# A change to a kernel

A Trainium2 kernel in Tile for eight cores. Each change is traced through the code before it is run; then its result is given, and at the end why.

## The inputs

From the reference program:

~~~python
kernel_name = 'mk_cond_seq_d1_seqx_r2_88543b'
~~~

The reference program's inputs, by name, type and shape, before any split over the cores:

~~~text
x: bfloat16 [4, 1024, 512]
cond_1024: bfloat16 [4, 512]
L0_cond_ln_g: bfloat16 [512]
L0_cond_ln_b: bfloat16 [512]
L0_cond_Wg: bfloat16 [512, 512]
L0_cond_bg: bfloat16 [512]
L0_cond_Wb: bfloat16 [512, 512]
L0_cond_bb: bfloat16 [512]
L0_cond_Wqkv: bfloat16 [1536, 512]
L0_cond_bqkv: bfloat16 [1536]
L0_cond_Wp: bfloat16 [512, 512]
L0_cond_bp: bfloat16 [512]
L0_cond_W1: bfloat16 [2048, 512]
L0_cond_b1: bfloat16 [2048]
L0_cond_W2: bfloat16 [512, 2048]
L0_cond_b2: bfloat16 [512]
~~~

## The kernel

This version passes the check below. Lines that stand in the diff are not repeated here, as marked.

~~~python
import concourse.bass as bass
import concourse.tile as tile
from concourse import mybir
from concourse.libnrt import (
    PhysicalAddress,
    get_dma_mask_from_physical,
    logical_to_physical_core_id,
)
from concourse.masks import make_identity
BF = mybir.dt.bfloat16
F32 = mybir.dt.float32
ACTF = mybir.ActivationFunctionType
# ... lines 13 to 21 stand in the diff
        "cond_1024": (("core_a", "core_b"), None),
    }
def _peer(arm, rank):
    lg = arm.logical - arm.logical % 8 + rank
    phys = logical_to_physical_core_id(lg, arm.node_id_4)
    pa = PhysicalAddress.from_phys(phys, node_id=arm.node_id_4)
    mask = get_dma_mask_from_physical(arm.pa.phys, phys)
# ... lines 29 to 37 stand in the diff
        tc.sbuf_pool(name="work", bufs=2) as wp,
        tc.psum_pool(name="ps_s", bufs=2) as ps_s,
# ... lines 40 to 315 stand in the diff
~~~

## The check

Each version is built for the chip and then run in the instruction-level simulator with its race detector on. The run must end, and the outputs must be finite and agree with the reference within bounds. A version can fail by a data race, a semaphore race, a deadlock, NaN or inf, wrong values, a read of memory that it has not written, or a refusal by the build. The simulator fills memory that was never written with NaN and refuses most reads of bytes that still belong to an earlier tile. Tile gives a tile its slot at its first write; tiles of one tag take their slots in the order in which the code first writes them, while other ready work may be reordered; a deadlock over slots is found when the kernel is built.

## Change 1, to the kernel above

~~~diff
--- before.py
+++ after.py
@@ -13,9 +13,12 @@
 ALU = mybir.AluOpType
 POOL = mybir.EngineType.Pool
 SP = mybir.EngineType.SP
+PE = mybir.EngineType.PE
+ACT = mybir.EngineType.Activation
+DVE = mybir.EngineType.DVE
 EPS = 1e-5
 SHIFT = 64.0
-QTILES = ((0, 3), (3, 1))
+INV = 1.0 / 512.0 ** 0.5
 def input_shard_spec():
     return {
         "x": (("core_a", "core_b"), "hbm", None),
@@ -29,9 +32,6 @@
     return pa.pnc, pa.rid, mask
 def kernel(tc, ins, outs):
     nc = tc.nc
-    x, cond = ins["x"], ins["cond_1024"]
-    out = outs[0]
-    W = lambda n: ins["L0_cond_" + n]
     with (
         tc.sbuf_pool(name="const", bufs=1) as cp,
         tc.sbuf_pool(name="pbuf", bufs=6) as pp,
@@ -40,276 +40,446 @@
         tc.psum_pool(name="ps_o", bufs=1) as ps_o,
         tc.psum_pool(name="ps_m", bufs=1) as ps_m,
     ):
-        KV = [cp.tile([128, 512 + 4 * 132], BF, name=f"kv{g}") for g in range(4)]
-        KVr = [cp.tile([128, 512 + 4 * 132], BF, name=f"kvr{g}") for g in range(4)]
-        rx = [cp.tile([128, 7, 512], BF, name=f"rx{t}") for t in range(4)]
-        yt = [cp.tile([128, 512], BF, name=f"y{t}") for t in range(4)]
+        k = _Kernel()
+        k.tc, k.nc, k.ins, k.out = tc, nc, ins, outs[0]
+        k.cp, k.pp, k.wp, k.ps_s, k.ps_o, k.ps_m = cp, pp, wp, ps_s, ps_o, ps_m
+        k.KV = [[cp.tile([128, 512 + 4 * 132], BF, name=f"kv{s}{g}") for g in range(4)] for s in range(2)]
+        k.rx = [cp.tile([128, 7, 512], BF, name=f"rx{t}") for t in range(3)]
+        k.rx3 = [cp.tile([128, 7, 256], BF, name=f"rx3{t}") for t in range(2)]
+        k.y = [cp.tile([128, 512], BF, name=f"y{t}") for t in range(3)]
+        k.y3 = [cp.tile([128, 256], BF, name=f"y3{t}") for t in range(2)]
         with tc.collective(
             replica_groups=[list(range(8))],
-            shared_outs=[t[:] for t in KVr] + [t[:] for t in rx],
-            sems=8,
+            shared_outs=[t[:] for t in k.KV[1] + k.rx + k.rx3],
+            sems=9,
         ) as cc:
-            _body(tc, ins, out, cc, cp, pp, wp, ps_s, ps_o, ps_m, KV, KVr, rx, yt)
-def _body(tc, ins, out, cc, cp, pp, wp, ps_s, ps_o, ps_m, KV, KVr, rx, yt):
-    nc = tc.nc
-    x, cond = ins["x"], ins["cond_1024"]
-    W = lambda n: ins["L0_cond_" + n]
-    wg = cp.tile([128, 4, 512], BF, name="wg")
-    wb = cp.tile([128, 4, 512], BF, name="wb")
-    wp_n = cp.tile([128, 4, 512], BF, name="wp_n")
-    wq_n = cp.tile([128, 4, 3, 512], BF, name="wq_n")
-    xs = cp.tile([128, 4, 512], BF, name="xs")
-    condb = cp.tile([128, 512], BF, name="condb")
-    vecs = cp.tile([4, 4 * 128 + 384], BF, name="vecs")
-    bpb = cp.tile([128, 512], BF, name="bpb")
-    xr = x[0, :, :].rearrange("(t p) d -> p t d", p=128)
-    wqr = W("Wqkv")[:, :].rearrange("(t p c) d -> p t c d", t=4, c=3)
-    nat = lambda n: W(n)[:, :].rearrange("(t p) d -> p t d", p=128)
-    nc.sync.dma_start(out=condb[:], in_=cond[0:1, :].partition_broadcast(128) if hasattr(cond[0:1, :], "partition_broadcast") else cond[0:1, :].to_broadcast([128, 512]))
-    nc.scalar.dma_start(out=wg[:], in_=nat("Wg"))
-    nc.sync.dma_start(out=xs[:, 0:2, :], in_=xr[:, 0:2, :])
-    nc.sync.dma_start(out=xs[:, 2:4, :], in_=xr[:, 2:4, :])
-    nc.scalar.dma_start(out=wq_n[:, 0, :, :], in_=wqr[:, 0, :, :])
-    for i, n in enumerate(("ln_g", "ln_b", "bg", "bb")):
-        nc.gpsimd.dma_start(out=vecs[:, i * 128:(i + 1) * 128], in_=W(n)[:].rearrange("(t p) -> t p", t=4))
-    nc.gpsimd.dma_start(out=vecs[:, 512:896], in_=W("bqkv")[:].rearrange("(t p) -> t p", t=4))
-    nc.sync.dma_start(out=wb[:], in_=nat("Wb"))
-    for g in range(1, 4):
-        nc.sync.dma_start(out=wq_n[:, g, :, :], in_=wqr[:, g, :, :])
-    nc.sync.dma_start(out=wp_n[:], in_=nat("Wp"))
-    bp1 = W("bp")[:].rearrange("(o d) -> o d", o=1)
-    nc.sync.dma_start(out=bpb[:], in_=bp1.partition_broadcast(128) if hasattr(bp1, "partition_broadcast") else bp1.to_broadcast([128, 512]))
-    ident = cp.tile([128, 128], BF, name="ident")
-    make_identity(nc, ident[:])
-    ident4 = ident[0:4, 0:4]
-    identf = cp.tile([128, 128], F32, name="identf")
-    nc.gpsimd.tensor_copy(out=identf[:], in_=ident[:])
-    onesf = cp.tile([128, 128], F32, name="onesf")
-    nc.gpsimd.memset(onesf[:], 1.0)
-    for g in range(4):
-        vv = KV[g][:, 512:].rearrange("p (t h e) -> p t h e", t=4, h=4)
-        nc.gpsimd.memset(vv[:, :, :, 32:33], 1.0)
-    vps = ps_m.tile([128, 1024], BF, name="vps", tag="m")
-    for i in range(4):
-        nc.tensor.transpose(vps[:, i * 4:(i + 1) * 4], vecs[:, i * 128:(i + 1) * 128], ident4)
-    bq3 = vecs[:, 512:896].rearrange("t (p c) -> t p c", c=3)
-    for c in range(3):
-        nc.tensor.transpose(vps[:, 16 + c * 4:20 + c * 4], bq3[:, :, c], ident4)
-    vT = cp.tile([128, 28], F32, name="vT")
-    nc.vector.tensor_copy(out=vT[:], in_=vps[:, 0:28])
-    lng, lnb, bg, bb = (vT[:, i * 4:(i + 1) * 4] for i in range(4))
-    bq, bv = vT[:, 16:20], vT[:, 24:28]
-    gam = cp.tile([128, 4], F32, name="gam")
-    bet = cp.tile([128, 4], F32, name="bet")
-    for src, dst in ((wg, gam), (wb, bet)):
-        for t in range(4):
-            junk = wp.tile([128, 512], BF, name="junk")
-            nc.vector.scalar_tensor_tensor(
-                out=junk[:], in0=src[:, t, :], scalar=1.0, in1=condb[:],
-                op0=ALU.mult, op1=ALU.mult, accum_out=dst[:, t:t + 1])
-    A = cp.tile([128, 4], F32, name="A")
-    C = cp.tile([128, 4], F32, name="C")
-    Cb = cp.tile([128, 4], BF, name="Cb")
-    nc.vector.tensor_add(out=gam[:], in0=gam[:], in1=bg)
-    nc.vector.tensor_mul(out=A[:], in0=gam[:], in1=lng)
-    nc.vector.tensor_add(out=bet[:], in0=bet[:], in1=bb)
-    nc.vector.tensor_mul(out=C[:], in0=gam[:], in1=lnb)
-    nc.vector.tensor_add(out=C[:], in0=C[:], in1=bet[:])
-    nc.vector.tensor_copy(out=Cb[:], in_=C[:])
-    epst = cp.tile([128, 1], F32, name="epst")
-    nc.vector.memset(epst[:], EPS)
-    mv = cp.tile([128, 4, 2], F32, name="mv")
-    for t in range(4):
-        st = wp.tile([128, 6], F32, name="st")
-        nc.vector.bn_stats(out=st[:], in_=xs[:, t, :])
-        nc.vector.bn_aggr(out=mv[:, t, :], in_=st[:])
-    lnv = cp.tile([128, 4], F32, name="lnv")
-    rstd = cp.tile([128, 4], F32, name="rstd")
-    nc.scalar.activation(lnv[:], mv[:, :, 1], ACTF.Ln, bias=epst[:])
-    nc.scalar.activation(rstd[:], lnv[:], ACTF.Exp, scale=-0.5)
-    xh = cp.tile([128, 4, 512], BF, name="xh")
-    for t in range(4):
-        nc.vector.tensor_scalar(out=xh[:, t, :], in0=xs[:, t, :], scalar1=mv[:, t, 0:1],
-                                scalar2=rstd[:, t:t + 1], op0=ALU.subtract, op1=ALU.mult)
-    hT = cp.tile([128, 4, 512], BF, name="hT")
-    for k in range(4):
-        tp = ps_s.tile([128, 3072], BF, name="tp", tag="s")
-        for t in range(4):
-            nc.tensor.transpose(tp[:, t * 128:(t + 1) * 128], xh[:, t, k * 128:(k + 1) * 128], ident[:])
-        nc.vector.tensor_scalar(out=hT[:, k, :], in0=tp[:, 0:512], scalar1=A[:, k:k + 1],
-                                scalar2=None, op0=ALU.mult)
-    wT = cp.tile([128, 4, 3, 4, 128], BF, name="wT")
-    qT = cp.tile([128, 4, 512], BF, name="qT")
-    qb = cp.tile([128, 4], F32, name="qb")
-    vb = cp.tile([128, 4], F32, name="vb")
-    def make_wT(g):
+            k.cc = cc
+            with tc.manual_schedule(engines={PE, ACT, DVE, POOL}):
+                k.head()
+                k.main()
+class _Kernel:
+    def W(self, n):
+        return self.ins["L0_cond_" + n]
+    def head(self):
+        tc, nc, cp, wp = self.tc, self.nc, self.cp, self.wp
+        W = self.W
+        x, cond = self.ins["x"], self.ins["cond_1024"]
+        wg = cp.tile([128, 4, 512], BF, name="wg")
+        wb = cp.tile([128, 4, 512], BF, name="wb")
+        wp_n = self.wp_n = cp.tile([128, 4, 512], BF, name="wp_n")
+        wq_n = self.wq_n = cp.tile([128, 4, 3, 512], BF, name="wq_n")
+        xs = self.xs = cp.tile([128, 4, 512], BF, name="xs")
+        condb = cp.tile([128, 512], BF, name="condb")
+        vecs = cp.tile([4, 4 * 128 + 384], BF, name="vecs")
+        bpb = self.bpb = cp.tile([128, 512], BF, name="bpb")
+        xr = x[0, :, :].rearrange("(t p) d -> p t d", p=128)
+        wqr = W("Wqkv")[:, :].rearrange("(t p c) d -> p t c d", t=4, c=3)
+        nat = lambda n: W(n)[:, :].rearrange("(t p) d -> p t d", p=128)
+        v4 = lambda n: W(n)[:].rearrange("(t p) -> t p", t=4)
+        nc.scalar.dma_start(out=condb[:], in_=cond[0:1, :].partition_broadcast(128))
+        nc.scalar.dma_start(out=wg[:], in_=nat("Wg"))
+        nc.scalar.dma_start(out=wq_n[:, 0, :, :], in_=wqr[:, 0, :, :])
+        nc.sync.dma_start(out=xs[:, 0:2, :], in_=xr[:, 0:2, :])
+        nc.sync.dma_start(out=xs[:, 2:4, :], in_=xr[:, 2:4, :])
+        for i, n in enumerate(("ln_g", "bg", "ln_b", "bb")):
+            nc.sync.dma_start(out=vecs[:, i * 128:(i + 1) * 128], in_=v4(n))
+        nc.sync.dma_start(out=vecs[:, 512:896], in_=v4("bqkv"))
+        nc.sync.dma_start(out=wb[:], in_=nat("Wb"))
+        for g in range(1, 4):
+            nc.sync.dma_start(out=wq_n[:, g, :, :], in_=wqr[:, g, :, :])
+        nc.sync.dma_start(out=wp_n[:], in_=nat("Wp"))
+        nc.sync.dma_start(out=bpb[:], in_=W("bp")[:].rearrange("(o d) -> o d", o=1).partition_broadcast(128))
+        zer = cp.tile([128, 512], BF, name="zer")
+        nc.vector.memset(zer[:], 0.0)
+        ident = self.ident = cp.tile([128, 128], BF, name="ident")
+        make_identity(nc, ident[:])
+        ident4 = ident[0:4, 0:4]
+        ones1 = self.ones1 = cp.tile([1, 128], BF, name="ones1")
+        nc.vector.memset(ones1[:], 1.0)
+        epst = cp.tile([128, 1], F32, name="epst")
+        nc.vector.memset(epst[:], EPS)
+        for g in range(4):
+            vv = self.KV[0][g][:, 512:].rearrange("p (t h e) -> p t h e", t=4, h=4)
+            nc.vector.memset(vv[:, :, :, 32:33], 1.0)
+        nhalf = self.nhalf = cp.tile([128, 4], F32, name="nhalf")
+        nc.vector.memset(nhalf[:], -0.5)
+        warm = cp.tile([128, 1], F32, name="warm")
+        nc.scalar.activation(warm[:], epst[:], ACTF.Exp)
+        wps = self.ps_o.tile([128, 512], F32, name="wps", tag="o")
+        def busy(n):
+            for _ in range(n):
+                nc.tensor.matmul(wps[:], lhsT=zer[:, 0:128], rhs=zer[:], start=True, stop=True, skip_group_check=True)
+        wT = self.wT = cp.tile([128, 4, 3, 4, 128], BF, name="wT")
+        hT = self.hT = cp.tile([128, 4, 512], BF, name="hT")
+        self.qT = cp.tile([128, 4, 512], BF, name="qT")
+        self.qb = cp.tile([128, 4], F32, name="qb")
+        self.vb = cp.tile([128, 4], F32, name="vb")
+        gam = cp.tile([128, 4], F32, name="gam")
+        bet = cp.tile([128, 4], F32, name="bet")
+        A = self.A = cp.tile([128, 4], F32, name="A")
+        C = self.C = cp.tile([128, 4], F32, name="C")
+        Cb = self.Cb = cp.tile([128, 4], BF, name="Cb")
+        mv = cp.tile([128, 4, 2], F32, name="mv")
+        rstd = cp.tile([128, 4], F32, name="rstd")
+        xh = cp.tile([128, 4, 512], BF, name="xh")
+        gm = cp.tile([128, 8, 512], BF, name="gm")
+        vT = cp.tile([128, 28], F32, name="vT")
+        lng, bg, lnb, bb = (vT[:, i * 4:(i + 1) * 4] for i in range(4))
+        self.bq, self.bv = vT[:, 16:20], vT[:, 24:28]
+        def accum(i, src, dst):
+            jk = wp.tile([128, 512], BF, name="jk", tag="jk")
+            nc.scalar.activation(jk[:], src, ACTF.Copy, accum_out=dst)
+        tw = self.ps_s.tile([128, 3, 1024], BF, name="tw", tag="s")
+        busy(8)
+        for c in (1, 0, 2):
+            for k in range(4):
+                nc.tensor.transpose(tw[:, c, k * 128:(k + 1) * 128], wq_n[:, 0, c, k * 128:(k + 1) * 128], ident[:])
+        vps = self.ps_m.tile([128, 1024], BF, name="vps", tag="m")
+        for i in range(4):
+            nc.tensor.transpose(vps[:, i * 4:(i + 1) * 4], vecs[:, i * 128:(i + 1) * 128], ident4)
+        bq3 = vecs[:, 512:896].rearrange("t (p c) -> t p c", c=3)
         for c in range(3):
-            tp = ps_m.tile([128, 1024], BF, name="wtp", tag="m")
+            nc.tensor.transpose(vps[:, 16 + c * 4:20 + c * 4], bq3[:, :, c], ident4)
+        busy(5)
+        for t in (0, 1):
+            nc.gpsimd.tensor_mul(out=gm[:, t, :], in0=wg[:, t, :], in1=condb[:])
+        for t in range(4):
+            st = wp.tile([128, 6], F32, name="st", tag="st")
+            nc.vector.bn_stats(out=st[:], in_=xs[:, t, :])
+            nc.vector.bn_aggr(out=mv[:, t, :], in_=st[:])
+        ve = cp.tile([128, 4], F32, name="ve")
+        nc.vector.tensor_scalar(out=ve[:], in0=mv[:, :, 1], scalar1=EPS, scalar2=None, op0=ALU.add)
+        nc.gpsimd.tensor_tensor(out=rstd[:], in0=ve[:], in1=nhalf[:], op=ALU.pow)
+        for t in (2, 3):
+            nc.vector.tensor_mul(out=gm[:, t, :], in0=wg[:, t, :], in1=condb[:])
+        nc.vector.tensor_copy(out=vT[:], in_=vps[:, 0:28])
+        for t in range(4):
+            nc.gpsimd.tensor_mul(out=gm[:, 4 + t, :], in0=wb[:, t, :], in1=condb[:])
+        accum(0, gm[:, 0, :], gam[:, 0:1])
+        nc.scalar.activation(wT[:, 0, 1, :, :], tw[:, 1, 0:512], ACTF.Copy)
+        accum(1, gm[:, 1, :], gam[:, 1:2])
+        nc.scalar.activation(wT[:, 0, 0, :, :], tw[:, 0, 0:512], ACTF.Copy)
+        accum(2, gm[:, 2, :], gam[:, 2:3])
+        accum(3, gm[:, 3, :], gam[:, 3:4])
+        nc.scalar.activation(wT[:, 0, 2, :, :], tw[:, 2, 0:512], ACTF.Copy)
+        for t in range(4):
+            nc.vector.tensor_scalar(out=xh[:, t, :], in0=xs[:, t, :], scalar1=mv[:, t, 0:1],
+                                    scalar2=rstd[:, t:t + 1], op0=ALU.subtract, op1=ALU.mult)
+            if t == 2:
+                nc.vector.tensor_add(out=gam[:], in0=gam[:], in1=bg)
+                nc.vector.tensor_mul(out=A[:], in0=gam[:], in1=lng)
+        th = self.ps_s.tile([128, 3, 2, 512], BF, name="th", tag="s")
+        for t in range(4):
             for k in range(4):
-                nc.tensor.transpose(tp[:, k * 128:(k + 1) * 128], wq_n[:, g, c, k * 128:(k + 1) * 128], ident[:])
-            nc.vector.tensor_copy(out=wT[:, g, c, :, :], in_=tp[:, 0:512])
-    def project(g):
-        bps = ps_m.tile([128, 512], F32, name="bps", tag="m")
+                nc.tensor.transpose(th[:, k // 2, k % 2, t * 128:(t + 1) * 128], xh[:, t, k * 128:(k + 1) * 128], ident[:])
+        for k in range(4):
+            if k % 2 == 0:
+                nc.vector.tensor_scalar(out=hT[:, k, :], in0=th[:, k // 2, k % 2, :], scalar1=A[:, k:k + 1],
+                                        scalar2=None, op0=ALU.mult)
+            else:
+                nc.scalar.activation(hT[:, k, :], th[:, k // 2, k % 2, :], ACTF.Copy, scale=A[:, k:k + 1])
+        tv = self.ps_m.tile([128, 2, 512], BF, name="tv", tag="m")
+        for i, c in enumerate((1, 0)):
+            for k in range(4):
+                nc.tensor.transpose(tv[:, i, k * 128:(k + 1) * 128], wq_n[:, 1, c, k * 128:(k + 1) * 128], ident[:])
+        pj = self.ps_s.tile([128, 3, 512], F32, name="pj0", tag="s")
+        for k in range(4):
+            nc.tensor.matmul(pj[:, 0, :], lhsT=wT[:, 0, 1, k, :], rhs=hT[:, k, :], start=(k == 0), stop=(k == 3))
+        for t in range(4):
+            accum(4 + t, gm[:, 4 + t, :], bet[:, t:t + 1])
+        nc.vector.tensor_copy(out=self.KV[0][0][:, 0:512], in_=pj[:, 0, :])
+        for k in range(4):
+            nc.tensor.matmul(pj[:, 1, :], lhsT=wT[:, 0, 0, k, :], rhs=hT[:, k, :], start=(k == 0), stop=(k == 3))
+        nc.vector.tensor_add(out=bet[:], in0=bet[:], in1=bb)
+        nc.vector.tensor_mul(out=C[:], in0=gam[:], in1=lnb)
+        nc.vector.tensor_add(out=C[:], in0=C[:], in1=bet[:])
+        nc.vector.tensor_copy(out=Cb[:], in_=C[:])
+        for i, c in enumerate((1, 0)):
+            nc.scalar.activation(wT[:, 1, c, :, :], tv[:, i, :], ACTF.Copy)
+        b = self.ps_o.tile([128, 512], F32, name="b0", tag="o")
+        self.bias_mm(0, b)
+        nc.vector.tensor_scalar(out=self.qT[:, 0, :], in0=pj[:, 1, :], scalar1=self.qb[:, 0:1], scalar2=None, op0=ALU.add)
+        for t in range(4):
+            for k in range(4):
+                nc.tensor.matmul(pj[:, 2, t * 128:(t + 1) * 128], lhsT=hT[:, k, t * 128:(t + 1) * 128],
+                                 rhs=wT[:, 0, 2, k, :], start=(t == 0 and k == 0), stop=(k == 3), skip_group_check=True)
+        self.v_evac(0, pj[:, 2, :])
+        scr = nc.dram_tensor("ac_scr", [2, 512], F32)
+        self.Abc = cp.tile([128, 512], F32, name="Abc")
+        self.Cbc = cp.tile([128, 512], F32, name="Cbc")
+        for i, (v, dst) in enumerate(((A, self.Abc), (C, self.Cbc))):
+            nc.sync.dma_start(out=scr[i, :].rearrange("(k p) -> p k", p=128), in_=v[:])
+            nc.sync.dma_start(out=dst[:], in_=scr[i:i + 1, :].partition_broadcast(128))
+    def bias_mm(self, g, b):
+        nc = self.nc
         for i, c in enumerate((0, 2)):
             for k in range(4):
-                nc.tensor.matmul(bps[:, i:i + 1], lhsT=wT[:, g, c, k, :], rhs=Cb[:, k:k + 1],
+                nc.tensor.matmul(b[:, i:i + 1], lhsT=self.wT[:, g, c, k, :], rhs=self.Cb[:, k:k + 1],
                                  start=(i == 0 and k == 0), stop=(k == 3), skip_group_check=True)
-        nc.vector.tensor_add(out=qb[:, g:g + 1], in0=bps[:, 0:1], in1=bq[:, g:g + 1])
-        nc.vector.tensor_add(out=vb[:, g:g + 1], in0=bps[:, 1:2], in1=bv[:, g:g + 1])
-        for c in (1, 0):
-            pj = ps_m.tile([128, 512], F32, name="pj", tag="m")
-            for k in range(4):
-                nc.tensor.matmul(pj[:], lhsT=wT[:, g, c, k, :], rhs=hT[:, k, :], start=(k == 0), stop=(k == 3))
-            if c == 0:
-                nc.vector.tensor_scalar(out=qT[:, g, :], in0=pj[:], scalar1=qb[:, g:g + 1], scalar2=None, op0=ALU.add)
+        nc.vector.tensor_add(out=self.qb[:, g:g + 1], in0=b[:, 0:1], in1=self.bq[:, g:g + 1])
+        nc.vector.tensor_scalar(out=self.vb[:, g:g + 1], in0=b[:, 1:2], scalar1=self.bv[:, g:g + 1], scalar2=INV,
+                                op0=ALU.add, op1=ALU.mult)
+    def v_evac(self, g, ps):
+        nc, cc = self.nc, self.cc
+        vv = self.KV[0][g][:, 512:].rearrange("p (t h e) -> p t h e", t=4, h=4)
+        nc.vector.tensor_copy(out=vv[:, :, :, 0:32], in_=ps.rearrange("p (t h e) -> p t h e", t=4, h=4))
+        for arm in self.tc.SwitchCoreId([POOL]):
+            pid, rid, mask = _peer(arm, (arm.logical % 8) ^ 1)
+            cc.remote_dma(self.KV[1][g][:], self.KV[0][g][:], remote_sem=cc.sems[g], pid=pid, routing_id=rid,
+                          dma_engine_mask=mask)
+        cc.wait_inc(cc.sems[g], 16, acquire=[self.KV[1][g][:]])
+    def wT_piece(self, g, c):
+        nc = self.nc
+        m = self.ps_m.tile([128, 1024], BF, name="wtp", tag="m")
+        for k in range(4):
+            nc.tensor.transpose(m[:, k * 128:(k + 1) * 128], self.wq_n[:, g, c, k * 128:(k + 1) * 128], self.ident[:])
+        nc.vector.tensor_copy(out=self.wT[:, g, c, :, :], in_=m[:, 0:512])
+    def wpT_piece(self, c):
+        nc = self.nc
+        m = self.ps_m.tile([128, 1024], BF, name="wptp", tag="m")
+        for d in range(4):
+            nc.tensor.transpose(m[:, d * 128:(d + 1) * 128], self.wp_n[:, d, c * 128:(c + 1) * 128], self.ident[:])
+        nc.vector.tensor_copy(out=self.wpT[:, c, :], in_=m[:, 0:512])
+    def bias_piece(self, g):
+        self.bias_mm(g, self.ps_m.tile([128, 512], F32, name="bps", tag="m"))
+    def proj_pieces(self, g, c):
+        nc, st = self.nc, {}
+        def piece(k):
+            if k == 0:
+                st["m"] = self.ps_m.tile([128, 512], F32, name="pj", tag="m")
+            m = st["m"]
+            if c < 2:
+                nc.tensor.matmul(m[:], lhsT=self.wT[:, g, c, k, :], rhs=self.hT[:, k, :], start=(k == 0), stop=(k == 3))
             else:
-                nc.vector.tensor_copy(out=KV[g][:, 0:512], in_=pj[:])
-        pv = ps_m.tile([128, 512], F32, name="pvj", tag="m")
-        for t in range(4):
-            for k in range(4):
-                nc.tensor.matmul(pv[:, t * 128:(t + 1) * 128], lhsT=hT[:, k, t * 128:(t + 1) * 128],
-                                 rhs=wT[:, g, 2, k, :], start=(t == 0 and k == 0), stop=(k == 3), skip_group_check=True)
-        vv = KV[g][:, 512:].rearrange("p (t h e) -> p t h e", t=4, h=4)
-        nc.vector.tensor_copy(out=vv[:, :, :, 0:32], in_=pv[:].rearrange("p (t h e) -> p t h e", t=4, h=4))
-        for arm in tc.SwitchCoreId([POOL]):
-            pid, rid, mask = _peer(arm, (arm.logical % 8) ^ 1)
-            cc.remote_dma(KVr[g][:], KV[g][:], remote_sem=cc.sems[g], pid=pid, routing_id=rid, dma_engine_mask=mask)
-        cc.wait_inc(cc.sems[g], 16, acquire=[KVr[g][:]])
-    o_sb = cp.tile([128, 4, 512], BF, name="o_sb")
-    INV = 1.0 / (512.0 ** 0.5)
-    def fills(ph, g):
-        q0, nq = QTILES[ph]
-        per = 4 // nq if nq < 3 else 1
-        res = []
-        for src in (0, 1):
-            for k0 in range(0, 4, per):
-                for h in range(4):
-                    res.append((g, h, [(src, k0 + i) for i in range(per)]))
-        return res
-    def attention(ph, groups, hook=None):
-        q0, nq = QTILES[ph]
-        wid = nq * 128
-        seq = [f for g in groups for f in fills(ph, g)]
-        opsum = {}
-        first = {}
-        left = {g: sum(len(f[2]) for f in seq if f[0] == g) * nq for g in groups}
-        for i in range(0, len(seq), 3):
-            sl = seq[i:i + 3]
-            s = ps_s.tile([128, 3, 512], F32, name="s", tag="s")
-            for b, (g, h, units) in enumerate(sl):
-                for j, (src, kt) in enumerate(units):
-                    kk = (KV, KVr)[src][g]
-                    nc.tensor.matmul(
-                        s[:, b, j * wid:(j + 1) * wid],
-                        lhsT=kk[32 * h:32 * h + 32, kt * 128:(kt + 1) * 128],
-                        rhs=qT[32 * h:32 * h + 32, g, q0 * 128:q0 * 128 + wid],
-                        start=True, stop=True, tile_position=(32 * h, 0), skip_group_check=True)
-            n = len(sl)
-            used = len(sl[0][2]) * wid
-            p = pp.tile([128, 3, 512], BF, name="p", tag="p")
-            nc.scalar.activation(p[:, 0:n, 0:used], s[:, 0:n, 0:used], ACTF.Exp, bias=nshift[:])
-            for b, (g, h, units) in enumerate(sl):
-                if g not in opsum:
-                    opsum[g] = ps_o.tile([128, 512], F32, name="o", tag="o")
-                    first[g] = True
-                o = opsum[g]
-                for j, (src, kt) in enumerate(units):
-                    kk = (KV, KVr)[src][g]
-                    vv = kk[:, 512:].rearrange("p (t h e) -> p t h e", t=4, h=4)
-                    for q in range(nq):
-                        left[g] -= 1
-                        nc.tensor.matmul(
-                            o[:, q * 132 + h * 33:q * 132 + h * 33 + 33],
-                            lhsT=p[:, b, j * wid + q * 128:j * wid + (q + 1) * 128],
-                            rhs=vv[:, kt, h, :],
-                            start=first[g], stop=(left[g] == 0), skip_group_check=True)
-                        first[g] = False
-                if left[g] == 0:
-                    ov = o[:, 0:nq * 132].rearrange("p (q h e) -> p q h e", q=nq, h=4)
-                    rc = wp.tile([128, 3, 4, 1], F32, name="rc")
-                    nc.vector.reciprocal(out=rc[:, 0:nq], in_=ov[:, :, :, 32:33])
-                    for q in range(nq):
-                        nc.vector.scalar_tensor_tensor(
-                            out=o_sb[:, q0 + q, g * 128:(g + 1) * 128].rearrange("p (h e) -> p h e", h=4),
-                            in0=ov[:, q, :, 0:32], scalar=INV,
-                            in1=rc[:, q].to_broadcast([128, 4, 32]),
-                            op0=ALU.mult, op1=ALU.mult)
-    nshift = cp.tile([128, 1], F32, name="nshift")
-    nc.vector.memset(nshift[:], -SHIFT)
-    wpT = cp.tile([128, 4, 512], BF, name="wpT")
-    def make_wpT():
-        for c in range(4):
-            tp = ps_m.tile([128, 1024], BF, name="wptp", tag="m")
-            for d in range(4):
-                nc.tensor.transpose(tp[:, d * 128:(d + 1) * 128], wp_n[:, d, c * 128:(c + 1) * 128], ident[:])
-            nc.vector.tensor_copy(out=wpT[:, c, :], in_=tp[:, 0:512])
-    Abc = cp.tile([128, 512], F32, name="Abc")
-    Cbc = cp.tile([128, 512], F32, name="Cbc")
-    xb = cp.tile([128, 4, 512], F32, name="xb")
-    def make_tail_consts():
-        for v, dst in ((A, Abc), (C, Cbc)):
-            dps = ps_m.tile([128, 512], F32, name="dps", tag="m")
-            for k in range(4):
-                dg = wp.tile([128, 128], F32, name="dg")
-                nc.gpsimd.tensor_scalar(out=dg[:], in0=identf[:], scalar1=v[:, k:k + 1], scalar2=0.0,
-                                        op0=ALU.mult, op1=ALU.add)
-                nc.tensor.matmul(dps[:, k * 128:(k + 1) * 128], lhsT=onesf[:], rhs=dg[:],
-                                 start=(k == 0), stop=True, skip_group_check=True)
-            nc.vector.tensor_copy(out=dst[:], in_=dps[:])
-        bps = ps_m.tile([128, 512], F32, name="bp_ps", tag="m")
-        for c in range(4):
-            vbb = wp.tile([128, 128], BF, name="vbb")
-            nc.gpsimd.tensor_scalar(out=vbb[:], in0=onesf[:], scalar1=vb[:, c:c + 1], scalar2=INV,
-                                    op0=ALU.mult, op1=ALU.mult)
-            nc.tensor.matmul(bps[:], lhsT=vbb[:], rhs=wpT[:, c, :], start=(c == 0), stop=(c == 3))
-        bpe = cp.tile([128, 512], F32, name="bpe")
-        nc.vector.tensor_add(out=bpe[:], in0=bps[:], in1=bpb[:])
-        for t in range(4):
-            nc.gpsimd.tensor_add(out=xb[:, t, :], in0=xs[:, t, :], in1=bpe[:])
-    def finish(t):
-        tp = ps_m.tile([128, 1024], BF, name="otp", tag="m")
-        for c in range(4):
-            nc.tensor.transpose(tp[:, c * 128:(c + 1) * 128], o_sb[:, t, c * 128:(c + 1) * 128], ident[:])
-        oT = wp.tile([128, 512], BF, name="oT")
-        nc.vector.tensor_copy(out=oT[:], in_=tp[:, 0:512])
-        pr = ps_m.tile([128, 512], F32, name="pr", tag="m")
-        for c in range(4):
-            nc.tensor.matmul(pr[:], lhsT=oT[:, c * 128:(c + 1) * 128], rhs=wpT[:, c, :], start=(c == 0), stop=(c == 3))
-        h1 = wp.tile([128, 512], F32, name="h1")
-        nc.vector.tensor_add(out=h1[:], in0=pr[:], in1=xb[:, t, :])
-        st = wp.tile([128, 6], F32, name="st2")
-        mv2 = wp.tile([128, 2], F32, name="mv2")
-        nc.vector.bn_stats(out=st[:], in_=h1[:])
+                for j in range(4):
+                    nc.tensor.matmul(m[:, k * 128:(k + 1) * 128], lhsT=self.hT[:, j, k * 128:(k + 1) * 128],
+                                     rhs=self.wT[:, g, 2, j, :], start=(k == 0 and j == 0), stop=(j == 3),
+                                     skip_group_check=True)
+            if k == 3:
+                if c == 0:
+                    nc.vector.tensor_scalar(out=self.qT[:, g, :], in0=m[:], scalar1=self.qb[:, g:g + 1],
+                                            scalar2=None, op0=ALU.add)
+                elif c == 1:
+                    nc.vector.tensor_copy(out=self.KV[0][g][:, 0:512], in_=m[:])
+                else:
+                    self.v_evac(g, m[:])
+        return [lambda k=k: piece(k) for k in range(4)]
+    def oT_piece(self, g):
+        nc = self.nc
+        m = self.ps_m.tile([128, 1024], BF, name="otp", tag="m")
+        for t in range(3):
+            nc.tensor.transpose(m[:, t * 128:(t + 1) * 128], self.o_sb[:, t, g * 128:(g + 1) * 128], self.ident[:])
+        nc.vector.tensor_scalar(out=self.oT[:, g, 0:384], in0=m[:, 0:384], scalar1=INV, scalar2=self.vb[:, g:g + 1],
+                                op0=ALU.mult, op1=ALU.add)
+    def out_pieces(self, t):
+        nc, wp, st = self.nc, self.wp, {}
+        def a(half):
+            if not half:
+                st["m"] = self.ps_m.tile([128, 512], F32, name="pr", tag="m")
+            for c in (0, 1) if not half else (2, 3):
+                nc.tensor.matmul(st["m"][:], lhsT=self.oT[:, c, t * 128:(t + 1) * 128], rhs=self.wpT[:, c, :],
+                                 start=(c == 0), stop=(c == 3))
+            if half:
+                h1 = wp.tile([128, 512], F32, name="h1", tag="h1")
+                nc.vector.tensor_add(out=h1[:], in0=st["m"][:], in1=self.xb[:, t, :])
+                self.norm2(h1[:], t)
+        return [lambda: a(0), lambda: a(1)]
+    def norm2(self, h1, t):
+        nc, wp = self.nc, self.wp
+        st = wp.tile([128, 6], F32, name="st2", tag="st2")
+        mv2 = wp.tile([128, 2], F32, name="mv2", tag="mv2")
+        r2 = wp.tile([128, 1], F32, name="r2", tag="r2")
+        u = wp.tile([128, 512], F32, name="u", tag="u")
+        hc = wp.tile([128, 512], F32, name="hc", tag="hc")
+        nc.vector.bn_stats(out=st[:], in_=h1)
         nc.vector.bn_aggr(out=mv2[:], in_=st[:])
-        l2 = wp.tile([128, 1], F32, name="l2")
-        r2 = wp.tile([128, 1], F32, name="r2")
-        nc.scalar.activation(l2[:], mv2[:, 1:2], ACTF.Ln, bias=epst[:])
-        nc.scalar.activation(r2[:], l2[:], ACTF.Exp, scale=-0.5)
-        u = wp.tile([128, 512], F32, name="u")
-        nc.vector.tensor_scalar(out=u[:], in0=h1[:], scalar1=mv2[:, 0:1], scalar2=r2[:], op0=ALU.subtract, op1=ALU.mult)
-        hc = wp.tile([128, 512], F32, name="hc")
-        nc.gpsimd.tensor_add(out=hc[:], in0=h1[:], in1=Cbc[:])
-        nc.vector.tensor_mul(out=u[:], in0=u[:], in1=Abc[:])
-        nc.vector.tensor_add(out=yt[t][:], in0=u[:], in1=hc[:])
-        nc.sync.dma_start(out=out[0, t * 128:(t + 1) * 128, :], in_=yt[t][:])
-        ov = out[:, :, :].rearrange("b (s t p) d -> p (b s) t d", s=2, t=4)
-        for arm in tc.SwitchCoreId([POOL, SP]):
+        nc.gpsimd.tensor_add(out=hc[:], in0=h1, in1=self.Cbc[:])
+        nc.vector.tensor_scalar(out=r2[:], in0=mv2[:, 1:2], scalar1=EPS, scalar2=None, op0=ALU.add)
+        nc.gpsimd.tensor_tensor(out=r2[:], in0=r2[:], in1=self.nhalf[:, 0:1], op=ALU.pow)
+        nc.vector.scalar_tensor_tensor(out=u[:], in0=h1, scalar=mv2[:, 0:1], in1=self.Abc[:],
+                                       op0=ALU.subtract, op1=ALU.mult)
+        nc.vector.scalar_tensor_tensor(out=self.y[t][:], in0=u[:], scalar=r2[:], in1=hc[:], op0=ALU.mult, op1=ALU.add)
+        nc.sync.dma_start(out=self.out[0, t * 128:(t + 1) * 128, :], in_=self.y[t][:])
+        self.to_rank0([(self.rx[t], self.y[t], self.cc.sems[4 + t], t, slice(0, 512))])
+    def to_rank0(self, parts):
+        nc, cc = self.nc, self.cc
+        ov = self.out[:, :, :].rearrange("b (s t p) d -> p (b s) t d", s=2, t=4)
+        for arm in self.tc.SwitchCoreId([POOL, SP]):
             r = arm.logical % 8
             if r:
                 pid, rid, mask = _peer(arm, 0)
-                cc.remote_dma(rx[t][:, r - 1, :], yt[t][:], remote_sem=cc.sems[4 + t], pid=pid, routing_id=rid,
-                              dma_engine_mask=mask)
+                for rx, y, sem, t, cols in parts:
+                    cc.remote_dma(rx[:, r - 1, :], y[:], remote_sem=sem, pid=pid, routing_id=rid, dma_engine_mask=mask)
             else:
                 total = sum(_peer(arm, k)[2].bit_count() for k in range(1, 8))
-                cc.wait_inc(cc.sems[4 + t], total, acquire=[rx[t][:]])
-                nc.sync.dma_start(out=ov[:, 1:8, t, :], in_=rx[t][:])
-    for g in range(4):
-        make_wT(g)
-        project(g)
-    make_wpT()
-    make_tail_consts()
-    attention(0, range(4))
-    for t in range(3):
-        finish(t)
-    attention(1, range(4))
-    finish(3)
+                for rx, y, sem, t, cols in parts:
+                    cc.wait_inc(sem, total, acquire=[rx[:]])
+                    nc.sync.dma_start(out=ov[:, 1:8, t, cols], in_=rx[:])
+    def slots(self):
+        res = []
+        p0 = [(0, g, h, [(s, kt)]) for g in range(4) for s in (0, 1) for kt in range(4) for h in range(4)]
+        p1 = [(1, g, h, [(s, kt) for kt in range(4)]) for g in range(4) for s in (0, 1) for h in range(4)]
+        for p in (p0, p1):
+            res += [p[i:i + 3] for i in range(0, len(p), 3)]
+        return res
+    def qk(self, sl):
+        nc = self.nc
+        s = self.ps_s.tile([128, 3, 512], F32, name="s", tag="s")
+        wid = (384, 128)[sl[0][0]]
+        for b, (ph, g, h, units) in enumerate(sl):
+            for j, (src, kt) in enumerate(units):
+                nc.tensor.matmul(
+                    s[:, b, j * wid:(j + 1) * wid],
+                    lhsT=self.KV[src][g][32 * h:32 * h + 32, kt * 128:(kt + 1) * 128],
+                    rhs=self.qT[32 * h:32 * h + 32, g, 384 * ph:384 * ph + wid],
+                    start=True, stop=True, tile_position=(32 * h, 0), skip_group_check=True)
+        p = self.pp.tile([128, 3, 512], BF, name="p", tag="p")
+        n, used = len(sl), wid * len(sl[0][3])
+        nc.scalar.activation(p[:, 0:n, 0:used], s[:, 0:n, 0:used], ACTF.Exp, bias=-SHIFT)
+        return [(f, p, b) for b, f in enumerate(sl)]
+    def pv(self, f, p, b):
+        nc = self.nc
+        ph, g, h, units = f
+        nq = (3, 1)[ph]
+        key = (ph, g)
+        if key not in self.left:
+            self.left[key] = 32 * nq
+            if ph == 0 or g in (0, 3):
+                self.o = self.ps_o.tile([128, 512], F32, name="o", tag="o")
+                self.fresh = True
+        base = 0 if ph == 0 or g == 3 else g * 132
+        vv = lambda src: self.KV[src][g][:, 512:].rearrange("p (t h e) -> p t h e", t=4, h=4)
+        for j, (src, kt) in enumerate(units):
+            for q in range(nq):
+                self.left[key] -= 1
+                c0 = base + q * 132 + h * 33
+                nc.tensor.matmul(self.o[:, c0:c0 + 33],
+                                 lhsT=p[:, b, j * 128 * nq + q * 128:j * 128 * nq + (q + 1) * 128],
+                                 rhs=vv(src)[:, kt, h, :], start=self.fresh, stop=(self.left[key] == 0),
+                                 skip_group_check=True)
+                self.fresh = False
+        if self.left[key] == 0:
+            self.normalize(ph, g, base)
+            return True
+        return False
+    def normalize(self, ph, g, base):
+        nc, wp = self.nc, self.wp
+        q0, nq = ((0, 3), (3, 1))[ph]
+        oc = wp.tile([128, 3, 4, 33], F32, name="oc", tag="oc")
+        rc = self.rc[:, q0:q0 + nq, g, :, :]
+        osb = self.o_sb[:, q0:q0 + nq, g * 128:(g + 1) * 128].rearrange("p q (h e) -> p q h e", h=4)
+        ov = self.o[:, base:base + nq * 132].rearrange("p (q h e) -> p q h e", q=nq, h=4)
+        if ph == 0:
+            nc.vector.tensor_copy(out=oc[:, 0:nq], in_=ov)
+            nc.vector.reciprocal(out=rc, in_=oc[:, 0:nq, :, 32:33])
+            nc.gpsimd.tensor_mul(out=osb, in0=oc[:, 0:nq, :, 0:32], in1=rc.to_broadcast([128, nq, 4, 32]))
+        else:
+            nc.vector.reciprocal(out=rc, in_=ov[:, :, :, 32:33])
+            nc.vector.tensor_mul(out=osb, in0=ov[:, :, :, 0:32], in1=rc.to_broadcast([128, nq, 4, 32]))
+    def main(self):
+        nc, cp = self.nc, self.cp
+        self.left = {}
+        self.o_sb = cp.tile([128, 4, 512], BF, name="o_sb")
+        self.oT = cp.tile([128, 4, 512], BF, name="oT")
+        self.rc = cp.tile([128, 4, 4, 4, 1], F32, name="rc")
+        self.wpT = cp.tile([128, 4, 512], BF, name="wpT")
+        self.xb = cp.tile([128, 3, 512], F32, name="xb")
+        slots = self.slots()
+        n = len(slots)
+        at = {}
+        put = lambda i, f: at.setdefault(i, []).append(f)
+        run = [lambda: self.wT_piece(1, 2), lambda: self.bias_piece(1)]
+        for g in (1, 2, 3):
+            if g > 1:
+                run += [lambda g=g, c=c: self.wT_piece(g, c) for c in (1, 0, 2)]
+                run += [lambda g=g: self.bias_piece(g)]
+            for c in (1, 0, 2):
+                run += self.proj_pieces(g, c)
+        for i, f in enumerate(run):
+            put(i * 31 // len(run), f)
+        put(15, lambda: self.oT_piece(0))
+        put(26, lambda: self.oT_piece(1))
+        put(37, lambda: self.oT_piece(2))
+        for c in range(4):
+            put(32 + 2 * c, lambda c=c: self.wpT_piece(c))
+        def xb():
+            for t in range(3):
+                nc.gpsimd.tensor_add(out=self.xb[:, t, :], in0=self.xs[:, t, :], in1=self.bpb[:])
+        put(13, xb)
+        put(24, self.tail_rows)
+        put(47, lambda: self.oT_piece(3))
+        for t in range(3):
+            for j, f in enumerate(self.out_pieces(t)):
+                put(48 + 2 * t + j, f)
+        queue, hold = [], None
+        for i in range(n):
+            new = self.qk(slots[i])
+            hold = None
+            while queue and queue[0][3] <= i - 2:
+                f, p, b, _ = queue[0]
+                if hold is not None and f[:2] != hold:
+                    break
+                queue.pop(0)
+                if self.pv(f, p, b) and f[0] == 0:
+                    hold = f[:2]
+            queue += [(f, p, b, i) for f, p, b in new]
+            for fn in at.get(i, ()):
+                fn()
+        self.tail(queue)
+    def tail_rows(self):
+        nc, cp = self.nc, self.cp
+        r = cp.tile([1, 512], F32, name="bc_r")
+        self.bc_hi = cp.tile([1, 512], BF, name="bc_hi")
+        self.bc_lo = cp.tile([1, 512], BF, name="bc_lo")
+        nc.vector.tensor_add(out=r[:], in0=self.Cbc[0:1, :], in1=self.bpb[0:1, :])
+        nc.vector.tensor_copy(out=self.bc_hi[:], in_=r[:])
+        nc.vector.tensor_sub(out=self.bc_lo[:], in0=r[:], in1=self.bc_hi[:])
+    def tail(self, queue):
+        nc, wp = self.nc, self.wp
+        oT = self.oT
+        def tr(ps, g):
+            nc.tensor.transpose(ps, self.o_sb[:, 3, g * 128:(g + 1) * 128], self.ident[:])
+            nc.vector.tensor_scalar(out=oT[:, g, 384:512], in0=ps, scalar1=INV, scalar2=self.vb[:, g:g + 1],
+                                    op0=ALU.mult, op1=ALU.add)
+        def pr(ps, g):
+            nc.tensor.matmul(ps, lhsT=oT[:, g, 384:512], rhs=self.wpT[:, g, :], start=False, stop=(g == 3))
+        last = queue[-1][3]
+        while queue and queue[0][3] < last:
+            f, p, b, _ = queue.pop(0)
+            self.pv(f, p, b)
+        t3 = self.ps_s.tile([128, 3, 512], F32, name="t3", tag="s")
+        tb = self.ps_m.tile([128, 1024], BF, name="tb", tag="m")
+        ha, hb = t3[:, 0, :], t3[:, 1, :]
+        for g in range(3):
+            tr(tb[:, g * 128:(g + 1) * 128], g)
+        nc.tensor.matmul(ha, lhsT=self.ident[:], rhs=self.xs[:, 3, :], start=True, stop=False)
+        nc.tensor.matmul(hb, lhsT=self.ident[:], rhs=self.xs[:, 3, :], start=True, stop=False)
+        nc.tensor.matmul(ha, lhsT=self.ones1[:], rhs=self.bpb[0:1, :], start=False, stop=False)
+        nc.tensor.matmul(hb, lhsT=self.ones1[:], rhs=self.bc_hi[:], start=False, stop=False)
+        nc.tensor.matmul(hb, lhsT=self.ones1[:], rhs=self.bc_lo[:], start=False, stop=False)
+        while queue:
+            f, p, b, _ = queue.pop(0)
+            self.pv(f, p, b)
+        for g in range(3):
+            pr(ha, g)
+            pr(hb, g)
+        tr(tb[:, 384:512], 3)
+        pr(ha, 3)
+        pr(hb, 3)
+        st = wp.tile([128, 6], F32, name="st2", tag="st2")
+        mv2 = wp.tile([128, 2], F32, name="mv2", tag="mv2")
+        r2 = wp.tile([128, 1], F32, name="r2", tag="r2")
+        u = wp.tile([128, 512], F32, name="u", tag="u")
+        nc.vector.bn_stats(out=st[:], in_=ha)
+        nc.vector.bn_aggr(out=mv2[:], in_=st[:])
+        nc.vector.tensor_scalar(out=r2[:], in0=mv2[:, 1:2], scalar1=EPS, scalar2=None, op0=ALU.add)
+        nc.gpsimd.tensor_tensor(out=r2[:], in0=r2[:], in1=self.nhalf[:, 0:1], op=ALU.pow)
+        nc.vector.scalar_tensor_tensor(out=u[:], in0=ha, scalar=mv2[:, 0:1], in1=self.Abc[:],
+                                       op0=ALU.subtract, op1=ALU.mult)
+        for j in range(2):
+            cs = slice(j * 256, (j + 1) * 256)
+            nc.vector.scalar_tensor_tensor(out=self.y3[j][:], in0=u[:, cs], scalar=r2[:], in1=hb[:, cs],
+                                           op0=ALU.mult, op1=ALU.add)
+            nc.sync.dma_start(out=self.out[0, 384:512, cs], in_=self.y3[j][:])
+        self.to_rank0([(self.rx3[j], self.y3[j], self.cc.sems[7 + j], 3, slice(j * 256, (j + 1) * 256))
+                       for j in range(2)])
~~~

### Trace

1. Diff in order.
- Constants: engine names PE, ACT, DVE are added, `QTILES` goes and `INV` becomes global.
- `kernel`: `KV` becomes two sets of four, `rx` is three tiles plus two half-width `rx3`, semaphores go from 8 to 9, and the body runs under `tc.manual_schedule(engines={PE, ACT, DVE, POOL})`.
- `head`: loads, `busy` matmuls into `wps` (tag "o"), `tw`/`th`/`pj0` on tag "s", `vps`/`tv` on tag "m", `b0` on tag "o", pow on Pool, and a DRAM scratch `ac_scr`.
- Helpers: `v_evac` (semaphores 0 to 3) and `wT_piece`, `wpT_piece`, `bias_piece`, `proj_pieces`, `oT_piece`, `out_pieces`, all on tag "m".
- `norm2`/`to_rank0`: semaphores 4 to 8.
- `slots`, `qk`, `pv`, `normalize`: tags "s", "p", "o".
- `main`: places pieces into slots through `put`. `tail`: `t3` on "s", `tb` on "m".

2. PSUM space. `ps_s` has 2 bufs of 6144 B, which is 6 banks. `ps_o` and `ps_m` have one buf of 2 KiB each. The total is 8 banks, so it fits. Tag "m" therefore has exactly one slot.

3. Semaphores. `sems[g]` takes g = 0..3 with 16 each. `sems[4 + t]` takes t = 0..2, giving 4..6, and the tail uses 7 and 8, so nine suffice. Each rank-0 wait uses its own semaphore and its own receive tile. No semaphore is shared.

4. Head order. PE runs `busy`, `tw`, `vps`, `busy`, `th`, `tv`, `pj0`. `tv` reuses the "m" slot after `nc.vector.tensor_copy(out=vT[:], in_=vps[:, 0:28])`. On DVE that copy stands before the `xh` loop and needs only PE work already issued. `pj0` needs the slot of `tw`, which ACT frees with the third `wT` copy. That copy stands behind `accum(3)`, whose input DVE wrote before `vT`. Pool writes `gm` 0 and 1 before `rstd`, which waits on `ve`, and DVE issues `ve` before `xh`. No cycle in the head.

5. Attention counts. Phase 0 has 4*2*4*4 = 128 items in 43 slots, the last holding two. Phase 1 has 32 items in 11 slots, so n = 54. For phase 0, `left` = 96, which is 32 units times 3. In phase 1, groups 0 to 2 share one "o" tile at columns 0, 132 and 264, ending at 396. Only the first matmul has `start`. By the Trainium skill's page on PSUM, it clears the bits of the whole bank, so later columns overwrite first and then add. The sums are right.

6. Live `p` tiles. At trip i, items up to i-2 are consumed. When a phase 0 group ends, `hold` pushes the rest to the next trip. At most slots i-3..i are then live, against 6 bufs. This closes.

7. Are K, Q and V ready before use? `run` has 2 + 12 + 16 + 16 = 46 entries, placed at `i * 31 // 46`. Group 1 ends at index 13, slot 8, and is first read in slot 10 (item 32). Group 2 ends at index 29, slot 19, and is first read in slot 21. Group 3 ends at index 45, slot 30, and is first read in slot 32. The writes come first.

8. Output values. `vb` is scaled by `INV` and added in `oT_piece` after normalization. Weights that sum to one make that equal to a V bias. The tail forms `u * r2 + hb` with hb holding h plus C. The algebra holds.

9. Can two open tiles of tag "m" meet? `proj_pieces` opens its tile at `if k == 0: st["m"] = self.ps_m.tile(...)`, writes it in pieces k = 0..3, and evacuates only in `if k == 3`. The tile therefore spans four `run` entries, which may be in different slots. The indices are: 0 and 1 opening; 2..13 group 1; 14..16 `wT` of group 2; 17 bias; 18..21 c=1; 22..25 c=0; 26..29 c=2; 30..32 `wT` of group 3; 33 bias; 34..37 c=1; 38..41 c=0; 42..45 c=2. Within `run` alone the tiles follow each other, so that part is sound.

10. The other "m" users during the run are `put(15, lambda: self.oT_piece(0))` and `put(26, lambda: self.oT_piece(1))`.
- Index 22: 682 // 46 = 14.
- Index 23: 713 // 46 = 15.
- Index 24: 744 // 46 = 16.
- Index 25: 775 // 46 = 16.

So at trip 15 the list is [index 23, `oT_piece(0)`]. The Q projection of group 2 has done k = 0 in trip 14 and k = 1 in trip 15; k = 2 and 3 come in trip 16. Between them, `oT_piece(0)` takes `m = self.ps_m.tile([128, 1024], BF, name="otp", tag="m")` and issues three transposes into it.

11. Is there an escape? The "m" slot still belongs to `pj`, whose last accesses are the k = 3 matmul and the DVE `tensor_scalar` into `qT[:, 2, :]`. The first transpose into `otp` needs that slot freed. PE is in the `manual_schedule` set, so the k = 2 matmul stands behind the transpose in PE's written order. The transpose waits for the release, the release waits for the evacuation, the evacuation waits for k = 3, and k = 3 waits behind the transpose. The cycle is closed. A free scheduler could have pulled k = 2 and 3 ahead; a fixed PE order cannot.

12. Trip 26: index 38 goes to 25, 39 and 40 to 26, and 41 to 27 (1271 // 46). Group 3's Q projection is open over 38..41, so `oT_piece(1)` lands inside it as well. Trips 32 to 38 hold only whole pieces, and `oT_piece(2)` at 37 meets no open tile. From 48 on, `out_pieces` run in consecutive trips with nothing on tag "m" between them.

13. Remaining places. The `ac_scr` write and its read are two DMAs on the sync queue. The Trainium skill's page on DMA says one queue does not order them, so they need a recorded dependency; the printed lines do not show whether raw DRAM accesses get one. `bias=-SHIFT` as an immediate is a form the skill's ScalarE page allows; the builder's handling is not shown. Both are only possible faults.

14. Weighing. The slot cycle at trip 15 follows from integer arithmetic, one "m" buffer and PE's fixed order, on every schedule. It is met while the kernel is built, before any simulated race could show. The scratch round trip and the float bias rank below it. The forecast is a deadlock over the "m" slot found at build.

Verdict before the run: it deadlocks (chance of passing: 12 in 100).

### Result

The version deadlocked.

~~~text
concourse.bass_interp.DeadlockException: Deadlock detected!
Tile otp_1707 (needed by I-1708, InstMatmult from kernel.py::271) is waiting for a slot of tag 'm' of pool 'ps_m' (bufs=1); all of that tag's slots are held by pj_1689.
If the tiles on a line above must be live at the same time, raise bufs= for their tag or give some of them another tag.
Core 0, ins I-1709, InstMatmult from kernel.py::271 deadlocked waiting for instruction I-1708, InstMatmult from kernel.py::271 to start in instruction I-1709
Core 0, ins I-1710, InstMatmult from kernel.py::271 deadlocked waiting for instruction I-1708, InstMatmult from kernel.py::271 to start in instruction I-1710
Core 0, ins I-1711, InstTensorScalarPtr from kernel.py::272 deadlocked waiting for instruction I-1708, InstMatmult from kernel.py::271 to complete in instruction I-1711
Core 0, ins I-1711, InstTensorScalarPtr from kernel.py::272 deadlocked waiting for instruction I-1710, InstMatmult from kernel.py::271 to complete in instruction I-1711
Core 0, ins I-1713, InstMatmult from kernel.py::331 deadlocked waiting for instruction I-1710, InstMatmult from kernel.py::271 to start in instruction I-1713
Core 0, ins I-1714, InstMatmult from kernel.py::331 deadlocked waiting for instruction I-1713, InstMatmult from kernel.py::331 to start in instruction I-1714
Core 0, ins I-1715, InstMatmult from kernel.py::331 deadlocked waiting for instruction I-1713, InstMatmult from kernel.py::331 to start in instruction I-1715
Core 0, ins I-1715, InstMatmult from kernel.py::331 deadlocked waiting for instruction I-1714, 
~~~

## Trying a fix

Steps 10 to 12 found this. In the message, `otp_1707` is the trip-15 `oT_piece(0)` tile, blocked at I-1708, and `pj_1689` is the group 2 Q tile holding "m". Both badly placed pieces need a trip whose `run` list has closed `pj`; 16 and 27 qualify.

~~~diff
--- before.py
+++ after.py
@@ -398,6 +398,6 @@
         for i, f in enumerate(run):
             put(i * 31 // len(run), f)
-        put(15, lambda: self.oT_piece(0))
-        put(26, lambda: self.oT_piece(1))
+        put(16, lambda: self.oT_piece(0))
+        put(27, lambda: self.oT_piece(1))
         put(37, lambda: self.oT_piece(2))
         for c in range(4):
~~~

Trip 16 runs indices 24 and 25, then `oT_piece(0)`; index 26 opens the next tile in trip 17. Trip 27 closes with index 41, and index 42 starts in 28. No tile or byte is added, and both pieces still precede `out_pieces` at 48. What the deadlock may have hidden is a race on `ac_scr` or a fault in the tail; those outweigh any risk of the move. Chance of passing: 73 in 100.

The patched version passed the check.

The pass confirms the placement: with `oT_piece(0)` in trip 16 and `oT_piece(1)` in trip 27, the build is accepted and the check passes, though the patched version was not run on a chip. It removes the slot cycle, and each of the two pieces now stands one trip later. The move from 26 to 27 was not tested alone, so the run does not prove it needed.

## Why change 1 failed

The deciding rule joins two facts. A tag with one buffer gives its slot to a new tile only after the last use of the old one, and `tc.manual_schedule` holds PE to the written order, so a transpose that waits for the slot cannot let the later matmuls of the open tile pass. The first is Tile's slot rule; the second the message bears out. Before the change, each "m" tile was written and evacuated before the next was opened.

On a chip. The build stops while the instructions are being ordered, so no program exists and nothing reaches a chip.

The trace in hindsight. The forecast was right, and the cause is the one traced. Steps 9 to 11 decided it, and they hold. Step 11 took the meaning of `manual_schedule` from its name; the message fits it. Its remark about a free scheduler was not run. Step 12's second collision recounts correctly, but the failing build stopped at the first; the patched version moves both pieces, so no run shows the second alone. Step 13's doubts, the `ac_scr` round trip and `bias=-SHIFT`, also stand in the patched version, so the check accepts both; the simulator settles nothing about the chip there.

To carry over. When a change splits a tile's writes into pieces interleaved by trip number under a fixed engine order, compute each piece's trip. With one buffer for the tag, check that no other tile of that tag has its first write ahead of an instruction on the same engine that the open tile's release still needs. With more buffers, the same check applies once open tiles hold them all.
